# A change to a kernel

A Trainium2 kernel in raw Bass. Each change is traced through the code before it is run; then its result is given, and at the end why.

## The inputs

From the reference program:

~~~python
kernel_name = 'mk_adj_preln_d4_adj_r2_b35f99'
~~~

The reference program's inputs, by name, type and shape:

~~~text
x: float32 [4096, 128]
adj: float32 [4096, 4096]
L0_gnn_W: float32 [128, 128]
L0_gnn_a1: float32 [128]
L0_gnn_a2: float32 [128]
L0_gnn_a_bias: float32 [1]
L1_gnn_t: float32 []
L1_gnn_alpha: float32 []
L1_gnn_beta: float32 []
L2_gnn_inlayer2: float32 [4096, 256]
L2_gnn_W1: float32 [128, 256]
L2_gnn_w2: float32 [128]
L2_gnn_b2: float32 []
L2_gnn_w3: float32 [128]
L2_gnn_b3: float32 []
L3_gnn_W0: float32 [3, 128, 128]
L3_gnn_b0: float32 [128]
L3_gnn_W1: float32 [3, 128, 128]
L3_gnn_b1: float32 [128]
~~~

## The kernel

This version passes the check below. Parts that the changes do not touch are left out, as marked.

~~~python
from contextlib import ExitStack
import concourse.bass as bass
from concourse import mybir
ALU = mybir.AluOpType
ACT = mybir.ActivationFunctionType
AXX = mybir.AxisListType.X
F32 = mybir.dt.float32
F16 = mybir.dt.float16
BF16 = mybir.dt.bfloat16
FP8 = mybir.dt.float8e5
U8 = mybir.dt.uint8
U16 = mybir.dt.uint16
# ... lines 13 to 15 left out
P = 128
CI = 512
IB = CI // P
SUBS = 4
ONE = 32768.0
# ... lines 21 to 23 left out
class Chain:
    def __init__(self, eng, sem):
        self.eng, self.sem, self.n = eng, sem, 0
    def done(self, ins):
        self.n += 1
        ins.then_inc(self.sem, 1)
        self.eng.wait_ge(self.sem, self.n)
class Net:
    def __init__(self, nc, ctx, dram):
        self.nc, self.ctx, self.dram = nc, ctx, dram
        self.phase_sems = []
        self.passed, self.phase = {}, 0
        self.N, self.D = dram["x"].shape
        self.NB = self.N // P
# ... lines 38 to 41 left out
    def sb(self, ctx, name, shape, dt):
        return ctx.enter_context(self.nc.sbuf_tensor(name, shape, dt))
    def ps(self, ctx, name, shape, dt=F32):
        return ctx.enter_context(self.nc.psum_tensor(name, shape, dt))
    def sem(self, name):
        s = self.nc.alloc_semaphore(name=name)
        self.phase_sems.append(s)
        return s
    def met(self, eng):
        key = str(eng.engine)
        if key not in self.passed:
            self.passed[key] = self.sem(f"passed{self.phase}_{len(self.passed)}")
        eng.sem_inc(self.passed[key], 1)
    def phase_end(self):
        self.nc.clear_and_free_semaphores(self.phase_sems)
        self.phase_sems, self.passed, self.phase = [], {}, self.phase + 1
        self.nc.all_engine_barrier()
def wait(eng, sem, value):
    if not (isinstance(value, int) and value <= 0):
        eng.wait_ge(sem, value)
def rotated(eng, last, first, step, head):
    for u in range(first[0]):
        step(0, u, False)
    with eng.Fori(0, last) as cc:
        for u in range(first[0], first[1]):
            step(cc, u, False)
        for u in range(first[0]):
            step(cc + 1, u, False)
            head(cc, u)
    for u in range(first[0], first[1]):
        step(last, u, True)
    for u in range(first[0]):
        head(last, u)
def rows_view(ap):
    return ap.rearrange("(b p) w -> p b w", p=P)
def newton_rsqrt(dve, ch, r, v, tmp):
    ch.done(dve.tensor_tensor(tmp, r, r, ALU.mult))
# ... lines 79 to 90 stand in the diff
    dve.tensor_scalar(mean, mean, 0.5, None, ALU.mult)
    dve.tensor_scalar(var, var, 1.0 / D, EPS, ALU.mult, ALU.add)
    ch.done(dve.tensor_tensor(tmp, tmp, tmp, ALU.mult))
    ch.done(dve.scalar_tensor_tensor(var, tmp, 0.25, var, ALU.mult, ALU.add))
    dve.reciprocal(tmp, var).then_inc(need_root, 1)
    for b in range(NB):
        last = dve.tensor_scalar(h[:, b, :], xt[:, b, :], mean[:, b:b + 1], 0.0, ALU.subtract, ALU.max)
        if b % 4 == 3:
            last.then_inc(centred, 1)
        if b == 7:
# ... lines 101 to 107 stand in the diff
    for b in range(h.shape[1]):
        if b % 4 == 0:
            act.wait_ge(centred, b // 4 + 1)
# ... lines 111 to 116 stand in the diff
    with ExitStack() as c:
        X = net.sb(c, "x_in", [P, NB, D], F32)
        XC = net.sb(c, "x_centred", [P, NB, D], F32)
        W = net.sb(c, "w_gat", [P, D], F32)
        W1 = net.sb(c, "w1_gat2", [P, E2 * D], F32)
        A12 = net.sb(c, "a12", [P, 2], F32)
        W23 = net.sb(c, "w23", [P, 2], F32)
        SC, VC = g["scalars"], g["score_vectors"]
        WT = net.sb(c, "w_gat_T", [P, D], F32)
        TT = net.sb(c, "transposed", [P, 2, 4, P], F32)
        MX = net.sb(c, "absmax", [P, 1], F32)
        MR = net.sb(c, "absmax_all", [P, 1], F32)
        st = net.sb(c, "ln_cols_in", [P, 4, NB], F32)
        ident, H = g["ident"], g["H"]
        pW = net.ps(c, "p_wt", [P, D])
        pV = net.ps(c, "p_vec", [P, 1 + E2, 2])
        pT = net.ps(c, "p_tr", [P, 2, 4, P])
        pS = net.ps(c, "p_scores", [P, NB, 2])
        ld_x, ld_w = net.sem("a_ld_x"), net.sem("a_ld_w")
        id0, id1 = net.sem("a_id0"), net.sem("a_ident")
        ch_s, pc_s = net.sem("a_dve_steps"), net.sem("a_act_steps")
        need_root, root_done = net.sem("a_need_root"), net.sem("a_root_done")
        centred, scaled = net.sem("a_centred"), net.sem("a_scaled")
        wt_ps, wt_sb, vec_ps, vec_sb = (net.sem(n) for n in ("a_wt_ps", "a_wt_sb", "a_vec_ps", "a_vec_sb"))
        h_rdy, tr_ps, tr_sb, tr_used, sc_ps = (net.sem(n) for n in ("a_h", "a_tr_ps", "a_tr_sb", "a_tr_used", "a_sc_ps"))
        mx_rdy, mx_all = net.sem("a_mx"), net.sem("a_mx_all")
        G = NB // 4
        with nc.Block() as block:
            @block.sync
            def _(sp):
                sp.dma_start(X[:, :, :], rows_view(dram["x"])).then_inc(ld_x, 16)
                for dst, src in ((W[:, :], dram["L0_gnn_W"]), (W1[:, :], dram["L2_gnn_W1"]),
                                 (A12[:, 0:1], dram["L0_gnn_a1"].unsqueeze(1)), (A12[:, 1:2], dram["L0_gnn_a2"].unsqueeze(1)),
                                 (W23[:, 0:1], dram["L2_gnn_w2"].unsqueeze(1)), (W23[:, 1:2], dram["L2_gnn_w3"].unsqueeze(1))):
                    sp.dma_start(dst, src).then_inc(ld_w, 16)
                for k, n in enumerate(("L0_gnn_a_bias", "L2_gnn_b2", "L2_gnn_b3", "L1_gnn_alpha", "L1_gnn_beta")):
                    sp.dma_start(SC[:, k:k + 1], dram[n].partition_broadcast(P)).then_inc(ld_w, 16)
            @block.gpsimd
            def _(pool):
# ... lines 156 to 162 left out
            def _(pe):
                pe.wait_ge(id1, 1)
                pe.wait_ge(ld_w, 16 * 11)
                pe.transpose(pW[:, :], W[:, :], ident[:, :]).then_inc(wt_ps, 1)
# ... lines 167 to 171 left out
                def project(n):
                    pe.wait_ge(tr_sb, n + 1)
                    for k in range(4):
                        last = pe.matmul(pS[:, 4 * n + k, :], TT[:, n % 2, k, :], VC[:, 0, :],
                                         start=True, stop=True, skip_group_check=True)
                    last.then_inc(tr_used, 1)
                for n in range(G):
                    pe.wait_ge(scaled, n + 1)
                    if n >= 2:
                        pe.wait_ge(tr_sb, n - 1)
                    for k in range(4):
                        last = pe.transpose(pT[:, n % 2, k, :], H[:, 4 * n + k, 0:D], ident[:, :])
                    last.then_inc(tr_ps, 1)
# ... lines 185 to 188 left out
                project(G - 1)
                pe.wait_ge(tr_used, G)
                pe.nop().then_inc(sc_ps, 1)
            @block.scalar
            def _(act):
# ... lines 194 to 196 left out
                nc.scalar.copy(WT[:, :], pW[:, :]).then_inc(wt_sb, 1)
                act.wait_ge(vec_ps, 1)
                nc.scalar.copy(VC[:, :, :], pV[:, :, :]).then_inc(vec_sb, 1)
                layernorm_scalar_part(act, nc, H[:, :, 0:D], st, need_root, root_done, centred, scaled)
                for n in range(G):
                    act.wait_ge(tr_ps, n + 1)
                    if n >= 2:
                        act.wait_ge(tr_used, n - 1)
                    nc.scalar.copy(TT[:, n % 2, :, :], pT[:, n % 2, :, :]).then_inc(tr_sb, 1)
                act.wait_ge(h_rdy, 1)
                pc.done(nc.scalar.activation(g["sig"][:, :], SC[:, 3:4], ACT.Exp, scale=-1.0))
                pc.done(nc.scalar.activation(g["exp_shift"][:, :], g["zero"][:, :], ACT.Exp,
                                             bias=g["neg_shift"][:, 0:1], scale=g["beta"][:, 0:1]))
            @block.vector
            def _(dve):
# ... lines 212 to 215 left out
                dve.wait_ge(ld_x, 16)
                layernorm_relu(net, dve, ch, X[:, :, :], XC[:, :, :], H[:, :, 0:D], st, need_root, root_done, centred)
                dve.wait_ge(ld_w, 16 * 11)
                ch.done(dve.tensor_scalar(g["neg_shift"][:, :], SC[:, 4:5], 0.0, -1.0, ALU.max, ALU.mult))
                ch.done(dve.tensor_scalar(g["beta"][:, :], SC[:, 4:5], 1.0, None, ALU.mult))
                dve.nop().then_inc(h_rdy, 1)
                dve.wait_ge(pc_s, 2)
                ch.done(dve.tensor_scalar(g["sig"][:, :], g["sig"][:, :], 1.0, None, ALU.add))
                ch.done(dve.reciprocal(g["sig"][:, :], g["sig"][:, :]))
                dve.wait_ge(sc_ps, 1)
                sc = g["score"][0]
                ch.done(dve.tensor_scalar(sc[:, 0, :], pS[:, :, 0], SC[:, 0:1], None, ALU.add))
                ch.done(dve.tensor_scalar(sc[:, 1, :], pS[:, :, 1], 1.0, None, ALU.mult))
                finish_scores(net, g, 0, dve, ch, MX, MR, mx_rdy, mx_all)
def finish_scores(net, g, k, dve, ch, MX, MR, mx_rdy, mx_all):
    sc = g["score"][k]
    ch.done(dve.tensor_scalar(sc[:, 2, :], sc[:, 1, :], g["slope"][k], None, ALU.mult))
    ch.done(dve.tensor_reduce(MX[:, :], sc[:, 1, :], AXX, ALU.max, apply_absolute_value=True))
    dve.nop().then_inc(mx_rdy, 1)
    dve.wait_ge(mx_all, 1)
    ch.done(dve.tensor_scalar(g["lift"][:, k:k + 1], MR[:, :], 1.0, None, ALU.add))
    ch.done(dve.tensor_scalar(sc[:, 3, :], sc[:, 1, :], g["lift"][:, k:k + 1], None, ALU.add))
def transpose_adj(net, g):
    nc, NB, NC, JS, PW = net.nc, net.NB, net.NC, net.JS, net.PW
    RING, TILES = 8, SUBS * IB
# ... lines 241 to 243 left out
    with ExitStack() as c:
# ... lines 245 to 249 left out
        pT = net.ps(c, "p_adjT", [P, 2, JS, P], BF16)
        pM = net.ps(c, "p_max", [P, IB, 2, P])
        pD = net.ps(c, "p_deg", [P, IB])
        E2 = net.dram["L2_gnn_inlayer2"].shape[1] // P
# ... lines 254 to 259 left out
        in2_ld, in2_ps, in2_sb, in2_scores, in2_read = (net.sem(f"b_in2_{n}") for n in ("ld", "ps", "sb", "scores", "read"))
        fin, mx_rdy, mx_all = net.sem("b_finish"), net.sem("b_mx"), net.sem("b_mx_all")
        in2_rows = net.dram["L2_gnn_inlayer2"].rearrange("(c i p) w -> p c i w", p=P, i=IB)
        ld = [net.sem(f"b_ld{k}") for k in range(RING)]
        transposed, staged = net.sem("b_transposed"), net.sem("b_staged")
        stored, kept = net.sem("b_stored"), net.sem("b_kept")
        degs, deg_read = net.sem("b_degrees"), net.sem("b_degree_read")
        maxed, max_ps = net.sem("b_maxed"), net.sem("b_max_ps")
        max_out, id_rdy = net.sem("b_max_out"), net.sem("b_ident16")
        rows = net.dram["adj"].rearrange("(c i p) j -> p c i j", p=P, i=IB)
# ... lines 270 to 280 left out
        with nc.Block() as block:
            @block.sync
            def _(sp):
                def load(cc, t):
                    sp.dma_start(A[:, t % RING, :], rows[:, cc, t % IB, (t // IB) * TC:(t // IB + 1) * TC]
                                 if isinstance(cc, int) else
                                 rows[:, ds(cc, 1), t % IB, (t // IB) * TC:(t // IB + 1) * TC].rearrange("p c j -> p (c j)")
                                 ).then_inc(ld[t % RING], 16)
# ... lines 289 to 303 left out
            def _(pe):
                pe.wait_ge(id_rdy, 1)
                pe.sem_inc(degs, SUBS)
                def tile(cc, t, last_chunk):
                    pe.wait_ge(ld[t % RING], cc * (16 * TILES // RING) + 16 * (t // RING + 1))
# ... lines 309 to 329 left out
                def behind(cc, t):
                    if t == 1:
                        degree(pe, cc, SUBS - 1)
                    if t == 5:
                        pe.wait_ge(max_out, cc + 2)
                        for k in range(2):
                            for i in range(IB):
                                last = pe.transpose(pM[:, i, k, :], MB[:, k, i * P:(i + 1) * P], ident[:, :])
                        last.then_inc(max_ps, 1)
                rotated(pe, NC - 1, (6, TILES), tile, behind)
            @block.scalar
            def _(act):
# ... lines 342 to 345 left out
                with act.Fori(0, NC) as cc:
                    for t in range(TILES):
# ... lines 348 to 354 left out
                        nc.scalar.activation(stage[:, q, :, i * P:(i + 1) * P], pT[:, t % 2, :, :], ACT.Copy,
                                             scale=ONE, saturate=False).then_inc(staged, 1)
                        if t == 5:
                            act.wait_ge(in2_ps, cc + 1)
                            act.wait_ge(in2_scores, cc + 1)
                            nc.scalar.copy(TI[:, :, :, :], pX[:, :, :, :]).then_inc(in2_sb, 1)
            @block.gpsimd
            def _(pool):
# ... lines 363 to 377 left out
            def _(dve):
# ... lines 379 to 384 left out
                def piece(cc, q, last):
# ... lines 386 to 390 left out
                    if q == 2:
                        dve.wait_ge(in2_scores, cc + 2)
                        dve.tensor_scalar(g["score"][1][:, 0, ds(cc * IB, IB)], pS[:, :, 0], g["scalars"][:, 1:2], None, ALU.add)
                        dve.tensor_scalar(g["score"][1][:, 1, ds(cc * IB, IB)], pS[:, :, 1], g["scalars"][:, 2:3], None,
                                          ALU.add).then_inc(in2_read, 1)
# ... lines 396 to 399 left out
                def tops(cc, u):
# ... lines 401 to 404 left out
                    dve.tensor_scalar(g["deg"][:, ds(cc * IB, IB)], pD[:, :], 1.0 / ONE, None,
                                      ALU.mult).then_inc(deg_read, 1)
# ... lines 407 to 409 left out
def running_max(net, dve, cc, jt, score, MA, piece, maxed, credit):
# ... lines 411 to 413 left out
    if jt < 2:
        dve.tensor_scalar(MA[:, jt % 2, :], piece, s, None, ALU.mult).then_inc(maxed, 1)
    else:
        dve.scalar_tensor_tensor(MA[:, jt % 2, :], piece, s, MA[:, jt % 2, :], ALU.mult, ALU.max).then_inc(maxed, 1)
def load_pieces(sp, g, net, arrived, used, per_piece, before=None):
# ... lines 419 to 432 left out
def attend_masked(net, g, m, H, num):
    nc, NB, NC, JS, D = net.nc, net.NB, net.NC, net.JS, net.D
# ... lines 435 to 440 left out
    with ExitStack() as c:
# ... lines 442 to 449 left out
        pH = net.ps(c, f"p_hsum{m}", [P, D + 1])
        names = ("steps", "diag", "rows_ps", "rows_sb", "hsum", "branch", "logit", "exped", "masked", "summed",
                 "acc_read", "out_dma", "ones_set", "out_free")
        (steps, diag, rows_ps, rows_sb, hs, branch, logit, exped, masked, summed,
         acc_read, out_dma, ones_set, out_free) = (net.sem(f"c{m}_{n}") for n in names)
        arrived = [net.sem(f"c{m}_piece{k}") for k in range(SUBS)]
# ... lines 456 to 458 left out
        with nc.Block() as block:
            @block.sync
            def _(sp):
                load_pieces(sp, g, net, arrived, masked, JS // 2)
            @block.gpsimd
            def _(pool):
# ... lines 465 to 472 left out
            def _(pe):
                pe.wait_ge(ones_set, 1)
                def rows(cc):
# ... lines 476 to 479 left out
                def pair(cc, u, last_chunk):
# ... lines 481 to 492 left out
                    if last_chunk:
                        for b in range(0 if u == AHEAD else 2 * u, 2 * u + 2):
                            last = pe.matmul(pH[:, :], ones[:, :], H[:, b, :], start=b == 0, stop=b == NB - 1)
                        if u == PAIRS - 1:
                            last.then_inc(hs, 1)
# ... lines 498 to 500 left out
            def _(act):
                act.sem_inc(acc_read, 1)
                act.sem_inc(out_free, 1)
                def rows(cc):
                    act.wait_ge(rows_ps, cc + 1)
                    net.met(act)
                    nc.scalar.copy(R[:, :, ds(cc * CI, CI)], pR[:, :, :]).then_inc(rows_sb, 1)
# ... lines 508 to 536 left out
            def _(dve):
                ch = Chain(dve, steps)
                dve.memset(ones[:, :], 1.0).then_inc(ones_set, 1)
# ... lines 540 to 545 left out
                def rows(cc):
# ... lines 547 to 552 left out
                def logits(cc, u):
# ... lines 554 to 556 left out
                    for k in range(2):
                        last = dve.scalar_tensor_tensor(T[:, u % RT, k, :], R[:, 0, ds(cc * CI, CI)],
                                                        sc[:, 1, 2 * u + k:2 * u + k + 1], T[:, u % RT, k, :],
                                                        ALU.add, ALU.max)
                    last.then_inc(logit, 1)
                def pair(cc, u, last_chunk):
                    if u + 1 < PAIRS:
                        logits(cc, u + 1)
                    elif not last_chunk:
# ... lines 566 to 570 left out
                    dve.scalar_tensor_tensor(T[:, u % RT, :, :], stage[:, q, k0:k0 + 2, :].bitcast(U8), float(ONE_BYTE),
                                             T[:, u % RT, :, :], ALU.subtract, ALU.min).then_inc(masked, 1)
                    if u == U_DIAG and not last_chunk:
                        rows(cc + 1)
                rows(0)
                logits(0, 0)
                rotated(dve, NC - 1, (AHEAD, PAIRS), pair, lambda cc, u: None)
                dve.wait_ge(hs, 1)
                dve.tensor_copy(g["hsum"][:, :], pH[:, :])
def attend_cosine(net, g, XT, HL, DH, num, maxima_out):
    nc, NB, NC, JS, D = net.nc, net.NB, net.NC, net.JS, net.D
# ... lines 582 to 586 left out
    with ExitStack() as c:
# ... lines 588 to 597 left out
        (cos, exped, prob, hi, lo, summed, acc_read, out_dma, maxed, max_out, max_dma,
         max_free, out_free) = (net.sem(f"d_{n}") for n in names)
        arrived = [net.sem(f"d_piece{k}") for k in range(SUBS)]
        num_rows = num.rearrange("(c i p) w -> p c i w", p=P, i=IB)
        with nc.Block() as block:
            @block.sync
            def _(sp):
                load_pieces(sp, g, net, arrived, summed, JS // 2)
            @block.gpsimd
            def _(pool):
# ... lines 608 to 622 left out
            def _(pe):
                def cosines(cc, u):
                    pe.wait_ge(exped, cc * PAIRS + u + 1)
                    for k in range(2):
                        jt = 2 * u + k
                        for n, (a, b) in enumerate(((0, 0), (0, 1), (1, 0))):
                            last = pe.matmul(pS[:, u % 2, k, :], XT[:, a, jt * P:(jt + 1) * P],
                                             XT[:, b, ds(cc * CI, CI)], start=n == 0, stop=n == 2)
                    last.then_inc(cos, 1)
                def pair(cc, u, last_chunk):
                    if u + 2 < PAIRS:
                        cosines(cc, u + 2)
                    elif not last_chunk:
# ... lines 636 to 642 left out
                    for k in range(2):
                        jt = 2 * u + k
                        for i in range(IB):
                            blk = slice(i * P, (i + 1) * P)
                            adj = stage[:, q, k0 + k, blk]
                            first, end = jt == 0, jt == NB - 1
                            pe.matmul(acc[:, i, 0:WH], PH[:, u % 2, k, blk], HL[:, jt, :],
                                      start=first, stop=end, skip_group_check=True)
                            pe.matmul(acc[:, i, D:WH], PL[:, u % 2, k, blk], HL[:, jt, D:WH],
                                      start=False, stop=end, skip_group_check=True)
                            for part in range(2):
                                last = pe.matmul(acc[:, i, WH:WO], adj, DH[:, part, jt, :],
# ... lines 655 to 660 left out
            def _(act):
# ... lines 662 to 664 left out
                def exps(cc, u):
                    act.wait_ge(cos, cc * PAIRS + u + 1)
                    wait(act, lo, cc * PAIRS + u - 1)
                    nc.scalar.activation(E[:, u % 2, :, :], pS[:, u % 2, :, :], ACT.Exp, bias=g["neg_shift"][:, 0:1],
                                         scale=g["beta"][:, 0:1]).then_inc(exped, 1)
                def pair(cc, u, last_chunk):
# ... lines 671 to 674 left out
                    nc.scalar.copy(PH[:, u % 2, :, :], E[:, u % 2, :, :]).then_inc(hi, 1)
                    if 1 <= u < PAIRS - 1:
                        exps(cc, u + 1)
                    elif u > 0 and not last_chunk:
# ... lines 679 to 686 left out
            def _(dve):
                dve.sem_inc(maxed, NB)
                dve.sem_inc(max_out, 1)
                def probs(cc, u):
# ... lines 691 to 695 left out
                    dve.scalar_tensor_tensor(E[:, u % 2, :, :], E[:, u % 2, :, :], g["exp_shift"][:, 0:1],
                                             stage[:, q, k0:k0 + 2, :], ALU.subtract, ALU.mult).then_inc(prob, 1)
# ... lines 698 to 704 left out
                        dve.wait_ge(maxed, cc * NB + 2 * NB)
                        dve.wait_ge(max_free, cc + 1)
                        dve.tensor_tensor(MB[:, :], MA[:, 0, :], MA[:, 1, :], ALU.max).then_inc(max_out, 1)
                def pair(cc, u, last_chunk):
                    if u == 1:
                        probs(cc, 1)
                    maxima(cc, u)
                    dve.wait_ge(hi, cc * PAIRS + u + 1)
                    dve.tensor_tensor(PL[:, u % 2, :, :], E[:, u % 2, :, :], PH[:, u % 2, :, :],
                                      ALU.subtract).then_inc(lo, 1)
                    if 1 <= u < PAIRS - 1:
                        probs(cc, u + 1)
                    elif u > 0 and not last_chunk:
                        probs(cc + 1, 0)
                def take(cc, u):
                    dve.wait_ge(summed, cc * PAIRS + PAIRS)
                    dve.wait_ge(out_free, cc + 1)
                    dve.tensor_scalar(O[:, 2:4, :], acc[:, 2:4, 0:WO], 1.0 / ONE, None, ALU.mult).then_inc(acc_read, 1)
                probs(0, 0)
                rotated(dve, NC - 1, (TAKE, PAIRS), pair, take)
def update(net, g, kind, NUM, X, x_src, num, x_dst, XT=None, HL=None, DH=None, HT=None, NT=None,
           maxima=None):
    nc, NB, D = net.nc, net.NB, net.D
    full = [P, NB, D]
# ... lines 729 to 735 stand in the diff
        pT = net.ps(c, f"p_up_t{kind}", [P, 2, 4, P])
        pW = net.ps(c, f"p_up_w{kind}", [P, 2, 4, P])
        if kind == 0:
            ones = net.sb(c, "ones_up", [P, P], F32)
# ... lines 740 to 748 stand in the diff
            def _(sp):
                rows = rows_view(num)
                if kind == 1:
                    sp.dma_start(NUM[:, :, :], rows[:, :, D:2 * D + 1]).then_inc(ld, 16)
                    sp.dma_start(XC, rows[:, :, 0:D]).then_inc(ld_lo, 16)
                    sp.dma_start(DH[:, :, :], rows[:, :, 2 * D + 1:3 * D + 1]).then_inc(ld_dif, 16)
                else:
                    sp.dma_start(NUM[:, :, :], rows).then_inc(ld, 16)
                sp.dma_start(X[:, :, :], rows_view(x_src)).then_inc(ld_x, 16)
                if kind == 1:
                    sp.dma_start(MX[:, :], maxima).then_inc(ld_mx, 16)
                if kind == 0:
                    sp.dma_start(W[:, :], net.dram["L0_gnn_W"]).then_inc(ld_x, 16)
                sp.wait_ge(xdone, 1)
                sp.dma_start(rows_view(x_dst), X[:, :, :]).then_inc(xout, 16)
                sp.wait_ge(xout, 16)
# ... lines 765 to 843 stand in the diff
                        dve.wait_ge(tr_ps, n + 1)
                        dve.tensor_reduce(g["top"][1][:, 4 * n:4 * n + 4], pT[:, n % 2, :, :], AXX,
                                          ALU.max).then_inc(turned, 1)
                else:
                    for n in range(G):
                        dve.wait_ge(told, n + 1)
                        dve.tensor_tensor(NT[:, 1, 4 * n:4 * n + 4, :], h[:, 4 * n:4 * n + 4, :],
                                          NT[:, 0, 4 * n:4 * n + 4, :], ALU.subtract)
            @block.tensor
            def _(pe):
                def turn(n, first, src, freed, need):
                    if n >= 2:
                        pe.wait_ge(freed, need + n - 1)
                    for k in range(4):
# ... lines 858 to 866 stand in the diff
                            if n >= 3:
                                pe.wait_ge(w_read, n - 2)
                            for k in range(4):
                                last = pe.matmul(pW[:, (n - 1) % 2, k, :], TT[:, (n - 1) % 2, k, :], W[:, :],
                                                 start=True, stop=True, skip_group_check=True)
                            last.then_inc(w_ps, 1)
                    pe.wait_ge(ones_set, 1)
                    for n in range(G):
                        pe.wait_ge(scaled, n + 1)
# ... lines 876 to 883 stand in the diff
                    for n in range(G):
                        turn(n, 0, lambda b: MX[:, b * P:(b + 1) * P], turned, 0)
                elif kind == 2:
                    for n in range(G):
                        pe.wait_ge(scaled, n + 1)
                        turn(n, 0, lambda b: h[:, b, :], tr_sb, 0)
# ... lines 890 to 920 stand in the diff
                        nc.scalar.copy(NT[:, 0, 4 * n:4 * n + 4, :], h[:, 4 * n:4 * n + 4, :]).then_inc(told, 1)
                        act.wait_ge(tr_ps, n + 1)
                        nc.scalar.copy(HT[:, 4 * n * P:4 * (n + 1) * P],
                                       pT[:, n % 2, :, :].rearrange("p k i -> p (k i)")).then_inc(tr_sb, 1)
def chebyshev(net, g, layer, W, B, HT, NT, N2, x_src, out):
    nc, NB, NC, JS, D = net.nc, net.NB, net.NC, net.JS, net.D
    stage, ident = g["stage"], g["ident"]
    with ExitStack() as c:
        T1 = net.sb(c, f"cheb_t{layer}", [P, 2, CI], F32)
        EX = net.sb(c, f"cheb_e{layer}", [P, 2, CI], F32)
        XR = net.sb(c, f"cheb_x{layer}", [P, IB, D], F32)
        pA = net.ps(c, f"p_prod{layer}", [P, 2, CI])
        pN = net.ps(c, f"p_nat{layer}", [P, IB, P])
        pO = net.ps(c, f"p_out{layer}", [P, CI])
        NAMES = ("used", "t1", "nat", "nat_hi", "nat_lo", "part", "part_read", "z", "ex", "xin", "y", "ynat", "xout",
                 "steps")
        sems = [{n: net.sem(f"e{layer}{product}_{n}") for n in NAMES} for product in range(2)]
        def programs(product):
            (used, t1, nat, nat_hi, nat_lo, part, part_read, zs, ex, xin, ys, ynat, xout, steps) = (sems[product][n] for n in NAMES)
            first = sems[0]
            arrived = [net.sem(f"e{layer}{product}_piece{k}") for k in range(SUBS)]
            SRC = NT if product == 0 else N2
            final = product == 1 and layer == 1
            xr_in = x_src.rearrange("(c i p) w -> p c i w", p=P, i=IB)
# ... lines 945 to 948 left out
            def pool_part(pool):
                if final:
                    with pool.Fori(0, NC) as cc:
# ... lines 952 to 955 left out
                        pool.dma_start(xr_out[:, ds(cc, 1), :, :].rearrange("p c i w -> p (c i) w"),
                                       XR[:, :, :]).then_inc(xout, 16)
                        pool.wait_ge(xout, cc * 16 + 16)
                    pool.wait_ge(xout, NC * 16)
            def pe_part(pe):
# ... lines 961 to 981 left out
                def behind(pp, u):
                    if u == 0:
                        weights(pp * 2 + 1, 1)
                    if u == 2 and final:
                        rows_back(pp * 2 + 1)
                def weights(cc, half):
                    pe.wait_ge(t1, cc + 3)
                    if product == 0:
# ... lines 990 to 994 left out
                        pe.matmul(pO[:, :], W[:, 0, :], HT[:, ds(cc * CI, CI)], start=True, stop=False)
                        pe.matmul(pO[:, :], W[:, 1, :], T1[:, half, :], start=False, stop=True).then_inc(part, 1)
                    else:
                        pe.wait_ge(part_read, cc + 1)
                        pe.matmul(pO[:, :], W[:, 2, :], T1[:, half, :], start=True, stop=True).then_inc(part, 1)
# ... lines 1000 to 1004 left out
                rotated(pe, NC // 2 - 1, (3, 2 * SUBS), piece, behind)
            def act_part(act):
# ... lines 1007 to 1010 left out
                with act.Fori(0, NC // 2) as pp:
                    for half in range(2):
# ... lines 1013 to 1016 left out
                        if product == 0:
                            act.wait_ge(nat, cc + 1)
                            net.met(act)
                            nc.scalar.copy(N2[:, 0, ds(cc * IB, IB), :], pN[:, :, :]).then_inc(nat_hi, 1)
# ... lines 1021 to 1023 left out
            def dve_part(dve):
# ... lines 1025 to 1028 left out
                with dve.Fori(0, NC) as cc:
                    cols = ds(cc * CI, CI)
                    if product == 0:
                        dve.wait_ge(nat_hi, cc + 1)
                        dve.tensor_tensor(N2[:, 1, ds(cc * IB, IB), :], pN[:, :, :], N2[:, 0, ds(cc * IB, IB), :],
                                          ALU.subtract).then_inc(nat_lo, 1)
                        dve.wait_ge(part, cc + 3)
                        dve.tensor_copy(HT[:, cols], pO[:, :]).then_inc(part_read, 1)
                    else:
                        dve.wait_ge(ys, cc + 1)
                        dve.wait_ge(part, cc + 3)
                        dve.scalar_tensor_tensor(EX[:, 1, :], pO[:, :], B, HT[:, cols], ALU.add, ALU.add).then_inc(part_read, 1)
# ... lines 1041 to 1048 left out
                        dve.scalar_tensor_tensor(dst, EX[:, 0, :], -1.0, EX[:, 1, :], ALU.add, ALU.add).then_inc(ys, 1)
                        if final:
                            dve.wait_ge(xin, cc * 16 + 16)
                            dve.wait_ge(nat, cc + 1)
                            dve.tensor_tensor(XR[:, :, :], XR[:, :, :], pN[:, :, :], ALU.add).then_inc(ynat, 1)
            return sp_part, pool_part, pe_part, act_part, dve_part
        first_product, second_product = programs(0), programs(1)
        with nc.Block() as block:
            @block.sync
            def _(sp):
# ... lines 1059 to 1061 left out
            def _(pool):
                second_product[1](pool)
            @block.tensor
            def _(pe):
# ... lines 1066 to 1068 left out
            def _(act):
# ... lines 1070 to 1072 left out
            def _(dve):
                first_product[4](dve)
                second_product[4](dve)
def rescale(net, g, W, HT, NT):
    nc, NB, NC, D = net.nc, net.NB, net.NC, net.D
    with ExitStack() as c:
        T = net.sb(c, "scaled", [P, 2, CI], F32)
        S = net.sb(c, "scales", [P, 2], F32)
        pN = net.ps(c, "p_scaled", [P, 2, IB, P])
        steps, sc, nat, hi, lo = (net.sem(f"f_{n}") for n in ("steps", "scaled", "nat", "hi", "lo"))
        def low_part(dve, n):
            blocks = slice(n * IB, (n + 1) * IB)
            dve.wait_ge(hi, n + 1)
            dve.tensor_tensor(NT[:, 1, blocks, :], pN[:, n % 2, :, :], NT[:, 0, blocks, :], ALU.subtract).then_inc(lo, 1)
        with nc.Block() as block:
            @block.vector
            def _(dve):
                ch = Chain(dve, steps)
                ch.done(dve.tensor_reduce(S[:, 0:1], HT[:, :], AXX, ALU.max, apply_absolute_value=True))
                ch.done(dve.tensor_scalar(S[:, 0:1], S[:, 0:1], 1e-30, 0.125, ALU.max, ALU.mult))
                ch.done(dve.reciprocal(S[:, 1:2], S[:, 0:1]))
                ch.done(dve.tensor_scalar(W[:, :, :], W[:, :, :], S[:, 0:1], None, ALU.mult))
                for n in range(NC):
                    cols = slice(n * CI, (n + 1) * CI)
# ... lines 1097 to 1104 left out
            def _(pe):
# ... lines 1106 to 1113 left out
            def _(act):
                for n in range(NC):
                    act.wait_ge(nat, n + 1)
                    nc.scalar.copy(NT[:, 0, n * IB:(n + 1) * IB, :], pN[:, n % 2, :, :]).then_inc(hi, 1)
def cheb_weights(net, WL, BL):
    nc = net.nc
    ld, steps = net.sem("w_ld"), net.sem("w_steps")
    with nc.Block() as block:
        @block.sync
        def _(sp):
            for n in range(2):
                sp.dma_start(WL[n][:, :, :], net.dram[f"L3_gnn_W{n}"].rearrange("k d f -> d k f")).then_inc(ld, 16)
                sp.dma_start(BL[n][:, :], net.dram[f"L3_gnn_b{n}"].unsqueeze(1)).then_inc(ld, 16)
        @block.vector
        def _(dve):
            ch = Chain(dve, steps)
            dve.wait_ge(ld, 64)
# ... lines 1131 to 1133 left out
def gnn_stack(nc, dram, out):
    with ExitStack() as ctx:
        net = Net(nc, ctx, dram)
        N, D, NB, NC = net.N, net.D, net.NB, net.NC
# ... lines 1138 to 1149 left out
        num = nc.dram_tensor("weighted_sums", [N, D + 1], F32, kind="Internal").ap()
# ... lines 1151 to 1160 left out
        with ExitStack() as c:
            HL = net.sb(c, "h_lo_hi", [P, NB, 2 * D + 1], F16)
            XT = net.sb(c, "unit_rows_T", [P, 2, N], F16)
            DH = net.sb(c, "dis_h", [P, 2, NB, D], F16)
            with ExitStack() as c2:
                NUM = net.sb(c2, "num0", [P, NB, D + 1], F32)
                X = DH.rearrange("p a b d -> p (a b d)").bitcast(F32).rearrange("p (b d) -> p b d", b=NB)
# ... lines 1168 to 1171 left out
        with ExitStack() as c:
            H = net.sb(c, "num1", [P, NB, D + 1], F32)
            with ExitStack() as c2:
                X = net.sb(c2, "x1", [P, NB, D], F32)
# ... lines 1176 to 1180 left out
        with ExitStack() as c:
# ... lines 1182 to 1187 left out
            with ExitStack() as c2:
                NUM = net.sb(c2, "num2", [P, NB, D + 1], F32)
                X = net.sb(c2, "x2", [P, NB, D], F32)
# ... lines 1191 to 1202 left out
def kernel(**inputs):
# ... lines 1204 to 1208 left out
    arrays, dram = {}, {}
    for name in _INS:
# ... lines 1211 to 1214 left out
        dram[name] = nc.dram_tensor(f"in_{name}_dram", a.shape, _mybir.dt.from_np(a.dtype), kind="ExternalInput").ap()
# ... lines 1216 to 1219 left out
~~~

## The check

Each version is built for the chip and then run in the instruction-level simulator with its race detector on. The run must end, and the outputs must be finite and agree with the reference within bounds. A version can fail by a data race, a semaphore race, a deadlock, NaN or inf, wrong values, a read of memory that it has not written, or a refusal by the build. The simulator fills memory that was never written with NaN and refuses most reads of bytes that still belong to an earlier tile. The race detector takes semaphore waits and drains, with what follows from them, as order. Queue order serves between TensorE's matmuls and transposes, except in the row-tile case below; on another engine it does not order a compute instruction's write after an earlier compute instruction's read, whatever the distance. It also counts as data races, when nothing orders them, two engines on one PSUM bank and 32-partition quadrant, reads included; two matmuls from different row tiles of one tiling mode into one bank and quadrant; and two Pool instructions in which different Q7 cores both read or both write the same 16 partitions, the cores being counted from each operand's start partition. A wait on an engine's compute instruction covers its earlier compute instructions. Most reads of SBUF or PSUM bytes last written under another tensor's name are refused, padding included.

## Change 1, to the kernel above

~~~diff
--- before.py
+++ after.py
@@ -79,12 +79,13 @@
     ch.done(dve.tensor_tensor(tmp, tmp, v, ALU.mult))
     ch.done(dve.tensor_scalar(tmp, tmp, -0.5, 1.5, ALU.mult, ALU.add))
     ch.done(dve.tensor_tensor(r, r, tmp, ALU.mult))
-def layernorm_relu(net, dve, ch, xt, xc, h, st, need_root, root_done, centred):
+def layernorm_relu(net, dve, ch, xt, xc, h, st, need_root, root_done, centred, have_stats=False):
     nc, NB, D = net.nc, net.NB, net.D
     mean, var, r, tmp = st[:, 0, :], st[:, 1, :], st[:, 2, :], st[:, 3, :]
-    for b in range(NB):
-        last = nc.vector.bn_stats(xc[:, b, 0:6], xt[:, b, :])
-    ch.done(last)
+    if not have_stats:
+        for b in range(NB):
+            last = nc.vector.bn_stats(xc[:, b, 0:6], xt[:, b, :])
+        ch.done(last)
     dve.tensor_tensor(mean, xc[:, :, 1], xc[:, :, 4], ALU.add)
     dve.tensor_tensor(tmp, xc[:, :, 1], xc[:, :, 4], ALU.subtract)
     ch.done(dve.tensor_tensor(var, xc[:, :, 2], xc[:, :, 5], ALU.add))
@@ -101,7 +102,7 @@
             dve.wait_ge(root_done, 1)
             newton_rsqrt(dve, ch, r, var, tmp)
             dve.nop().then_inc(need_root, 1)
-def layernorm_scalar_part(act, nc, h, st, need_root, root_done, centred, scaled):
+def layernorm_scalar_part(act, nc, h, st, need_root, root_done, centred, scaled, behind=None):
     act.wait_ge(need_root, 1)
     nc.scalar.activation(st[:, 2, :], st[:, 3, :], ACT.Sqrt).then_inc(root_done, 1)
     act.wait_ge(need_root, 2)
@@ -111,6 +112,8 @@
         last = nc.scalar.activation(h[:, b, :], h[:, b, :], ACT.Copy, scale=st[:, 2, b:b + 1])
         if b % 4 == 3:
             last.then_inc(scaled, 1)
+            if behind:
+                behind(b // 4)
 def setup(net, g):
     nc, dram, NB, D = net.nc, net.dram, net.NB, net.D
     E2 = dram["L2_gnn_inlayer2"].shape[1] // P
@@ -729,7 +732,7 @@
     XC = g["stage"].rearrange("p q k i -> p (q k i)").bitcast(F32).rearrange("p (b d) -> p b d", b=NB)
     h, ident = NUM[:, :, 0:D], g["ident"]
     with ExitStack() as c:
-        st = net.sb(c, f"ln_cols{kind}", [P, 4, NB], F32)
+        st = net.sb(c, f"ln_cols{kind}", [P, 8, NB], F32)
         W = net.sb(c, f"w_up{kind}", [P, D], F32) if kind == 0 else None
         TT = net.sb(c, f"tt_up{kind}", [P, 2, 4, P], F32) if kind == 0 else None
         MX = net.sb(c, "maxima_in", [P, net.N], F32) if kind == 1 else None
@@ -740,9 +743,10 @@
             pH = net.ps(c, "p_hsum_up", [P, D])
         names = ("ld", "ld_x", "ld_lo", "ld_mx", "ld_dif", "steps", "act_steps", "att", "tr_ps", "tr_sb", "tr_sb2", "w_ps", "w_read", "need_root",
                  "root_done", "xdone", "xout", "ask", "told", "turned", "centred", "scaled", "ones_set",
-                 "hsum", "spread")
+                 "hsum", "spread", "inverse", "high", "unit", "dis_h")
         (ld, ld_x, ld_lo, ld_mx, ld_dif, steps, act_steps, att, tr_ps, tr_sb, tr_sb2, w_ps, w_read, need_root, root_done, xdone, xout,
-         ask, told, turned, centred, scaled, ones_set, hs, spread) = (net.sem(f"u{kind}_{n}") for n in names)
+         ask, told, turned, centred, scaled, ones_set, hs, spread, inverse, high,
+         unit, dis_h) = (net.sem(f"u{kind}_{n}") for n in names)
         G = NB // 4
         with nc.Block() as block:
             @block.sync
@@ -765,79 +769,95 @@
             @block.vector
             def _(dve):
                 ch = Chain(dve, steps)
-                e, rz = st[:, 0, :], st[:, 1, :]
+                e, rz, nsq, dg = (st[:, k, :] for k in (4, 5, 6, 7))
+                r, tmp = st[:, 2, :], st[:, 3, :]
+                four = [slice(4 * n, 4 * n + 4) for n in range(G)]
                 if kind == 0:
                     dve.memset(ones[:, :], 1.0).then_inc(ones_set, 1)
-                dve.wait_ge(ld, 16)
+                    ch.done(dve.tensor_scalar(dg, g["deg"][:, :], 1.0, None, ALU.max))
+                    dve.reciprocal(g["dis"][:, :], dg).then_inc(ask, 1)
+                    dve.wait_ge(told, 1)
+                    newton_rsqrt(dve, ch, g["dis"][:, :], dg, tmp)
                 if kind == 1:
+                    dve.wait_ge(ld, 16)
                     dve.wait_ge(ld_lo, 16)
                     ch.done(dve.tensor_scalar(g["hsum"][:, :], g["hsum"][:, :], g["exp_shift"][:, 0:1], None, ALU.mult))
                     ch.done(dve.tensor_tensor(h, h, XC, ALU.add))
                     ch.done(dve.tensor_tensor(NUM[:, :, :], NUM[:, :, :],
                                               g["hsum"][:, :].unsqueeze(1).to_broadcast([P, NB, D + 1]), ALU.add))
-                else:
-                    ch.done(dve.tensor_scalar(e, g["deg"][:, :], 0.5, None, ALU.is_lt))
-                    for b in range(NB):
-                        last = dve.scalar_tensor_tensor(NUM[:, b, :], g["hsum"][:, 0:D + 1], e[:, b:b + 1], NUM[:, b, :],
-                                                        ALU.mult, ALU.add)
-                    ch.done(last)
-                ch.done(dve.reciprocal(rz, NUM[:, :, D]))
-                wide = rz.unsqueeze(2).to_broadcast(full)
-                if kind != 1:
-                    dve.wait_ge(ld_x, 32 if kind == 0 else 16)
-                if kind == 0:
-                    ch.done(dve.tensor_tensor(XC, h, wide, ALU.mult))
-                    dve.nop().then_inc(att, 1)
-                    for n in range(G):
-                        dve.wait_ge(w_ps, n + 1)
-                        last = dve.tensor_tensor(X[:, 4 * n:4 * n + 4, :], X[:, 4 * n:4 * n + 4, :], pW[:, n % 2, :, :],
-                                                 ALU.add)
-                        last.then_inc(w_read, 1)
-                    dve.wait_ge(w_read, G)
-                elif kind == 1:
-                    ch.done(dve.tensor_tensor(XC, h, wide, ALU.mult))
+                    ch.done(dve.reciprocal(rz, NUM[:, :, D]))
+                    ch.done(dve.tensor_tensor(XC, h, rz.unsqueeze(2).to_broadcast(full), ALU.mult))
                     dve.wait_ge(ld_x, 16)
                     ch.done(dve.scalar_tensor_tensor(X[:, :, :], XC, g["sig"][:, 0:1], X[:, :, :], ALU.mult, ALU.add))
                     dve.wait_ge(spread, 1)
                     ch.done(dve.tensor_tensor(X[:, :, :], X[:, :, :], DH[:, :, :], ALU.add))
                 else:
-                    ch.done(dve.tensor_tensor(XC, h, wide, ALU.mult))
-                    ch.done(dve.tensor_tensor(X[:, :, :], X[:, :, :], XC, ALU.add))
+                    ch.done(dve.tensor_scalar(e, g["deg"][:, :], 0.5, None, ALU.is_lt))
+                    dve.wait_ge(ld, 16)
+                    def softmax_rows(n):
+                        for b in range(4 * n, 4 * n + 4):
+                            last = dve.scalar_tensor_tensor(NUM[:, b, :], g["hsum"][:, :], e[:, b:b + 1], NUM[:, b, :],
+                                                            ALU.mult, ALU.add)
+                        ch.done(last)
+                        dve.reciprocal(rz[:, four[n]], NUM[:, four[n], D]).then_inc(inverse, 1)
+                    def residual(n):
+                        if kind == 0:
+                            dve.wait_ge(w_ps, n + 1)
+                            rows = pW[:, n % 2, :, :]
+                        else:
+                            dve.wait_ge(att, n + 1)
+                            rows = XC[:, four[n], :]
+                        dve.tensor_tensor(X[:, four[n], :], X[:, four[n], :], rows, ALU.add).then_inc(w_read, 1)
+                        dve.wait_ge(w_read, n + 1)
+                        for b in range(4 * n, 4 * n + 4):
+                            last = nc.vector.bn_stats(XC[:, b, 0:6], X[:, b, :])
+                        ch.done(last)
+                    for n in range(G + 2):
+                        if n < G:
+                            softmax_rows(n)
+                        if n == 2:
+                            dve.wait_ge(ld_x, 32 if kind == 0 else 16)
+                        if n >= 2:
+                            residual(n - 2)
                 if kind != 0:
                     dve.nop().then_inc(xdone, 1)
-                layernorm_relu(net, dve, ch, X[:, :, :], XC, h, st, need_root, root_done, centred)
+                layernorm_relu(net, dve, ch, X[:, :, :], XC, h, st, need_root, root_done, centred, have_stats=kind != 1)
                 if kind == 0:
-                    nsq, tmp, r = st[:, 0, :], st[:, 1, :], st[:, 2, :]
-                    ch.done(dve.tensor_scalar(st[:, 3, :], g["deg"][:, :], 1.0, None, ALU.max))
-                    ch.done(dve.reciprocal(g["dis"][:, :], st[:, 3, :]))
-                    dve.wait_ge(told, 1)
-                    ch.done(dve.tensor_reduce(nsq, XC, AXX, ALU.add))
+                    less = dg[:, 0:1]
+                    ch.done(dve.tensor_scalar(less, g["sig"][:, :], -1.0, -1.0, ALU.mult, ALU.add))
+                    for n in range(G):
+                        dve.wait_ge(scaled, n + 1)
+                        for b in range(4 * n, 4 * n + 4):
+                            dve.scalar_tensor_tensor(XC[:, b, :], h[:, b, :], 1.0, h[:, b, :], ALU.mult, ALU.mult,
+                                                     accum_out=nsq[:, b:b + 1])
+                        last = dve.scalar_tensor_tensor(X[:, four[n], :], h[:, four[n], :], less, X[:, four[n], :],
+                                                        ALU.mult, ALU.add)
+                    last.then_inc(xdone, 1)
+                    dve.wait_ge(xdone, 1)
                     ch.done(dve.tensor_scalar(nsq, nsq, COS_EPS * COS_EPS, None, ALU.max))
-                    ch.done(dve.reciprocal(tmp, nsq))
-                    dve.nop().then_inc(ask, 1)
-                    dve.wait_ge(told, 3)
+                    dve.reciprocal(tmp, nsq).then_inc(ask, 1)
+                    for n in range(G):
+                        dve.wait_ge(high, n + 1)
+                        dve.tensor_tensor(HL[:, four[n], 0:D], h[:, four[n], :], HL[:, four[n], D:2 * D], ALU.subtract)
+                    dve.memset(HL[:, :, 2 * D:2 * D + 1], 1.0)
+                    dve.wait_ge(told, 2)
                     newton_rsqrt(dve, ch, r, nsq, tmp)
-                    newton_rsqrt(dve, ch, g["dis"][:, :], st[:, 3, :], tmp)
-                    ch.done(dve.tensor_tensor(XC, h, r.unsqueeze(2).to_broadcast(full), ALU.mult))
-                    dve.nop().then_inc(att, 1)
+                    for n in range(G):
+                        dve.tensor_tensor(XC[:, four[n], :], h[:, four[n], :],
+                                          r[:, four[n]].unsqueeze(2).to_broadcast([P, 4, D]), ALU.mult).then_inc(unit, 1)
+                    for n in range(G + 1):
+                        if n < G:
+                            dve.wait_ge(tr_sb, G + n + 1)
+                            dve.tensor_tensor(XT[:, 1, 4 * n * P:4 * (n + 1) * P],
+                                              pT[:, n % 2, :, :].rearrange("p k i -> p (k i)"),
+                                              XT[:, 0, 4 * n * P:4 * (n + 1) * P], ALU.subtract).then_inc(turned, 1)
+                        if n >= 1:
+                            dve.wait_ge(spread, n)
+                            dve.tensor_tensor(DH[:, 1, four[n - 1], :], XC[:, four[n - 1], :], DH[:, 0, four[n - 1], :],
+                                              ALU.subtract)
                     dve.wait_ge(hs, 1)
-                    ch.done(dve.tensor_copy(g["hsum"][:, 0:D], pH[:, :]))
+                    dve.tensor_copy(g["hsum"][:, 0:D], pH[:, :])
                     dve.memset(g["hsum"][:, D:D + 1], float(net.N))
-                    ch.done(dve.tensor_scalar(tmp[:, 0:1], g["sig"][:, :], -1.0, -1.0, ALU.mult, ALU.add))
-                    ch.done(dve.scalar_tensor_tensor(X[:, :, :], h, tmp[:, 0:1], X[:, :, :], ALU.mult, ALU.add))
-                    dve.nop().then_inc(xdone, 1)
-                    dve.wait_ge(told, 4)
-                    dve.tensor_tensor(HL[:, :, 0:D], h, HL[:, :, D:2 * D], ALU.subtract)
-                    dve.memset(HL[:, :, 2 * D:2 * D + 1], 1.0)
-                    for n in range(G):
-                        dve.wait_ge(tr_sb, G + n + 1)
-                        dve.tensor_tensor(XT[:, 1, 4 * n * P:4 * (n + 1) * P], pT[:, n % 2, :, :].rearrange("p k i -> p (k i)"),
-                                          XT[:, 0, 4 * n * P:4 * (n + 1) * P], ALU.subtract).then_inc(turned, 1)
-                    dve.wait_ge(turned, G)
-                    ch.done(dve.tensor_tensor(XC, h, g["dis"][:, :].unsqueeze(2).to_broadcast(full), ALU.mult))
-                    dve.nop().then_inc(ask, 1)
-                    dve.wait_ge(told, 5)
-                    dve.tensor_tensor(DH[:, 1, :, :], XC, DH[:, 0, :, :], ALU.subtract)
                 elif kind == 1:
                     dve.memset(NUM[:, :, D:D + 1], 1.0)
                     for n in range(G):
@@ -858,9 +878,9 @@
                         last = pe.transpose(pT[:, n % 2, k, :], src(4 * n + k), ident[:, :])
                     last.then_inc(tr_ps, 1)
                 if kind == 0:
-                    pe.wait_ge(att, 1)
                     for n in range(G + 1):
                         if n < G:
+                            pe.wait_ge(att, n + 1)
                             turn(n, 0, lambda b: XC[:, b, :], tr_sb, 0)
                         if n >= 1:
                             pe.wait_ge(tr_sb, n)
@@ -876,8 +896,8 @@
                         for b in range(4 * n, 4 * n + 4):
                             last = pe.matmul(pH[:, :], ones[:, :], h[:, b, :], start=b == 0, stop=b == NB - 1)
                     last.then_inc(hs, 1)
-                    pe.wait_ge(att, 2)
                     for n in range(G):
+                        pe.wait_ge(unit, n + 1)
                         turn(n, 1, lambda b: XC[:, b, :], turned, 0)
                 elif kind == 1:
                     pe.wait_ge(ld_mx, 16)
@@ -890,31 +910,43 @@
             @block.scalar
             def _(act):
                 if kind == 0:
-                    for n in range(G):
-                        act.wait_ge(tr_ps, n + 1)
-                        if n >= 2:
-                            act.wait_ge(w_ps, n - 1)
-                        nc.scalar.copy(TT[:, n % 2, :, :], pT[:, n % 2, :, :]).then_inc(tr_sb, 1)
+                    act.wait_ge(ask, 1)
+                    nc.scalar.activation(g["dis"][:, :], g["dis"][:, :], ACT.Sqrt).then_inc(told, 1)
+                if kind != 1:
+                    for n in range(G + 1):
+                        if n < G:
+                            act.wait_ge(inverse, n + 1)
+                            for b in range(4 * n, 4 * n + 4):
+                                last = nc.scalar.activation(XC[:, b, :], h[:, b, :], ACT.Copy, scale=st[:, 5, b:b + 1])
+                            last.then_inc(att, 1)
+                        if n >= 1 and kind == 0:
+                            act.wait_ge(tr_ps, n)
+                            if n >= 3:
+                                act.wait_ge(w_ps, n - 2)
+                            nc.scalar.copy(TT[:, (n - 1) % 2, :, :], pT[:, (n - 1) % 2, :, :]).then_inc(tr_sb, 1)
                 if kind == 1:
                     act.wait_ge(ld_dif, 16)
                     for b in range(NB):
                         last = nc.scalar.activation(DH[:, b, :], DH[:, b, :], ACT.Copy, scale=g["dis"][:, b:b + 1])
                     last.then_inc(spread, 1)
-                layernorm_scalar_part(act, nc, h, st, need_root, root_done, centred, scaled)
+                def high_half(n):
+                    act.wait_ge(scaled, n + 1)
+                    nc.scalar.copy(HL[:, 4 * n:4 * n + 4, D:2 * D], h[:, 4 * n:4 * n + 4, :]).then_inc(high, 1)
+                layernorm_scalar_part(act, nc, h, st, need_root, root_done, centred, scaled,
+                                      behind=high_half if kind == 0 else None)
                 if kind == 0:
-                    act.wait_ge(scaled, G)
-                    nc.scalar.activation(XC, h, ACT.Square).then_inc(told, 1)
-                    act.wait_ge(ask, 1)
-                    nc.scalar.activation(st[:, 2, :], st[:, 1, :], ACT.Sqrt).then_inc(told, 1)
-                    nc.scalar.activation(g["dis"][:, :], g["dis"][:, :], ACT.Sqrt).then_inc(told, 1)
-                    nc.scalar.copy(HL[:, :, D:2 * D], h).then_inc(told, 1)
+                    act.wait_ge(ask, 2)
+                    nc.scalar.activation(st[:, 2, :], st[:, 3, :], ACT.Sqrt).then_inc(told, 1)
+                    act.wait_ge(xout, 16)
                     for n in range(G):
                         act.wait_ge(tr_ps, G + n + 1)
                         nc.scalar.copy(XT[:, 0, 4 * n * P:4 * (n + 1) * P],
                                        pT[:, n % 2, :, :].rearrange("p k i -> p (k i)")).then_inc(tr_sb, 1)
-                    act.wait_ge(ask, 2)
-                    act.wait_ge(xout, 16)
-                    nc.scalar.copy(DH[:, 0, :, :], XC).then_inc(told, 1)
+                        for b in range(4 * n, 4 * n + 4):
+                            last = nc.scalar.activation(XC[:, b, :], h[:, b, :], ACT.Copy, scale=g["dis"][:, b:b + 1])
+                        last.then_inc(dis_h, 1)
+                        act.wait_ge(dis_h, n + 1)
+                        nc.scalar.copy(DH[:, 0, 4 * n:4 * n + 4, :], XC[:, 4 * n:4 * n + 4, :]).then_inc(spread, 1)
                 elif kind == 2:
                     for n in range(G):
                         act.wait_ge(scaled, n + 1)
~~~

### Trace

1. Hunks in order.
   - `layernorm_relu` gains `have_stats`, which skips the `bn_stats` loop.
   - `layernorm_scalar_part` gains `behind`, called after each `scaled` increment.
   - `update`: `st` grows from 4 to 8 column rows; new semaphores `inverse`, `high`, `unit`, `dis_h`.
   - DVE: `dis` is computed first in kind 0; kinds 0 and 2 run groups of four blocks through `softmax_rows` and `residual`; the `ld_x` wait moves to trip n == 2. The kind 0 tail is grouped, over `XC`, `X`, `HL`, `XT`, `DH`, `hsum`.
   - PE: `att` is waited per group and `unit` per group.
   - ACT: performs the division into `XC`, the `TT` copies, `HL` high halves, `XT` high, and `XC` and `DH` per group.

2. Opening exchange, kind 0. DVE finishes `dg` through `ch.done`, writes `dis` with `reciprocal(...).then_inc(ask, 1)`, then `wait_ge(told, 1)`. ACT waits `ask` 1 and writes the square root with `told` 1. `newton_rsqrt` follows with a wait at every step. Its `tmp` is row 3 and `dg` is row 7, so nothing overlaps. Both directions are ordered.

3. Columns. `e` is row 4, `rz` row 5, `nsq` row 6, `dg` row 7. ACT reads `st[:, 5, b:b + 1]` after `inverse` n+1, carried by the reciprocal of group n. The `NUM` writes of that group finished under `ch.done(last)` before that reciprocal. Closed.

4. Softmax and product pipeline, kind 0, by trips.
   - DVE n=0: `softmax_rows(0)`, inverse 1. n=1: inverse 2. n=2: inverse 3, then the `ld_x` wait, then `residual(0)` waits `w_ps` 1.
   - ACT n=0: scales group 0, att 1. n=1: att 2, waits `tr_ps` 1, copies to `TT[0]`, tr_sb 1.
   - PE n=0: att 1, transposes group 0 into `pT[0]`. n=1: att 2, transposes group 1, waits `tr_sb` 1, multiplies `TT[0]` by `W`, w_ps 1.
   No wait loops back: `w_ps` 1 needs only inverse 2. At a middle trip, DVE n=3 waits `w_ps` 2; PE's trip 2 needs att 3, hence inverse 3, already given. PE's trip 3 needs `w_read` 1, given by `residual(0)`. At the last trips, DVE n=G+1 waits `w_ps` G, which PE gives on trip G with `w_read` G-2 met. No deadlock.

5. Slots. ACT writes `TT[(n-1)%2]` for n >= 3 after `w_ps` n-2, so group n-3 has been multiplied. PE writes `pT[n%2]` after `tr_sb` n-1, so group n-2 has been copied. `pW[(n-1)%2]` waits `w_read` n-2, so group n-3 has been added. Each half is one 2 KiB bank, so PE and its reader stay on different banks. Closed.

6. Who loads `W` before its first read by PE? SP issues `NUM` with `ld`, `X` with `ld_x`, then `sp.dma_start(W[:, :], net.dram["L0_gnn_W"]).then_inc(ld_x, 16)`. Before the change PE stood on `pe.wait_ge(att, 1)`, and that increment was made by DVE after `dve.wait_ge(ld_x, 32 if kind == 0 else 16)`. So `W` was covered through DVE.
   Now `att` comes from ACT, which waits `inverse` and not `ld_x`. DVE gives inverse 1, 2 and 3 before its `if n == 2: dve.wait_ge(ld_x, ...)`. The chain to the first `pe.matmul(pW[:, 0, k, :], TT[:, 0, k, :], W[:, :], ...)` is `ld` 16, inverse 2, att 2, `tr_ps` 1, `tr_sb` 1. None contains `ld_x`.

7. Could PE have its own `ld_x` wait? The printed PE lines run without a gap from `def turn` through the diff's context to the matmul: `att`, `turn` (only `freed` for n >= 2), `tr_sb` n, `w_read` for n >= 3. None is on `ld_x`. Does `ld` 16 imply `W`? `NUM` is issued earlier than `W`, and the Trainium skill's DMA page says even the same queue gives no completion order. For groups 0 and 1 no edge exists on any schedule: group 1's matmul on trip 2 waits att 3, given from inverse 3, also before the wait. Group 2's matmul waits `w_read` 1, which follows the `ld_x` wait. The DMA write of `W` and the TensorE reads of it are unordered.

8. Stats. `residual` waits `w_read` n+1 on its own add, then `bn_stats` writes `XC[:, b, 0:6]`. PE's transposes of that `XC` group precede the matmul counted by `w_ps` n+1, so they are covered. In kind 2, DVE's read of `XC` is covered by the same `w_read` wait, and ACT's write by `att` n+1. Kind 2 uses no `W`, and its `X` is touched only after `ld_x`.

9. Kind 0 tail. DVE's accumulating squares and `X` update follow `scaled` n+1; `less` overwrites a `dg` column that Newton finished reading. `xdone` is waited before `nsq` is read. ACT's `HL` high half follows `scaled`, and DVE's low half follows `high`. Newton on `r` follows `told` 2. `unit` lets PE read `XC`; ACT rewrites group n after `tr_ps` G+n+1. `DH` overlays `X`, and ACT waits `xout` 16 before writing it; DVE's half follows `spread`. `pT` in the second pass is freed by `turned`, after both ACT's and DVE's reads. All close.

10. Ranking. The missing order on `W` (steps 6 and 7) is the only fault found and exists on every schedule. If the simulated transfer has not landed at the read, the same hole could show as a read of unwritten memory; with the race detector on, unordered access to `W` is the forecast form. Expected failure: a data race between the load of `W` and the first two groups' matmuls in `update` kind 0.

Verdict before the run: it fails with a data race (chance of passing: 5 in 100).

### Result

The version failed with a data race.

~~~text
RaceCondition: Single-core race (core 0)
READ(w_up0) without proper synchronization with prior op WRITE(w_up0) that updates u0_ld_x to 32, but this READ only waited on u0_ld_x >= 0 since its last clear or decrement (192 increments before that are not counted). The prior op is SDMA packets on HWDGE queue of SP (qSPDynamicHW) engines 0,1,2,3,4,5,6,7,8,9,10,11,12,13,14,15 (#182 on engine 0).
Prior Instruction I-2963 :  SP DMACopy out=[dt.float32@w_up0_set:[[128, 128], [1, 128]]] in=[dt.float32@in_L0_gnn_W_dram_set:[[128, 128], [1, 128]]] queue=qSPDynamicHW mode=Copy oob_is_err=True cce_op=AluOpType.bypass single_packet=False ant_dge_precooked=True  update:S[u0_ld_x]+=16
Current Instruction I-3287 :  PE Matmult wait:S[u0_tr_sb]>=1 out=[dt.float32@p_up_w0_set:[[1024, 128], [1, 128]]] in=[dt.float32@w_up0_set:[[128, 128], [1, 128]], dt.float32@tt_up0_set:[[1024, 128], [1, 128]]] start_tensor_calc=True stop_tensor_calc=True tile_size=(128, 128) tile_position=(0, 0) 
~~~

## Trying a fix

Steps 6 and 7 found this: SP's copy I-2963 raises `u0_ld_x` to 32, and PE's matmul I-3287, behind only `u0_tr_sb` >= 1, reads `w_up0`. A repair must put a wait for 32 on PE before its first use of `W`.

~~~diff
--- before.py
+++ after.py
@@ -879,4 +879,5 @@
                     last.then_inc(tr_ps, 1)
                 if kind == 0:
+                    pe.wait_ge(ld_x, 32)
                     for n in range(G + 1):
                         if n < G:
~~~

Only the loads of `X` and `W` raise `ld_x` in kind 0, so 32 proves that both landed before any matmul reads `W`. SP issues them without waiting on PE, so no cycle forms, and no semaphore or byte is added. The remaining risk is a second fault hidden behind this one, in the regrouped tail over `XC`, `DH` and `HL`; its printed waits all close, so passing is likely. Chance of passing: 87 in 100.

The patched version passed the check.

The pass confirms that the count of 32 supplies the missing order; the patched version was not run on a chip. The fault is mended with more order than needed: the first transposes read neither `W` nor `X`, yet now stand behind both loads. "must put a wait for 32 on PE" is too strong: a semaphore for `W` alone would do.

## Why change 1 failed

Before the change PE waited for `att`, which DVE raised only behind its own `ld_x` wait for 32, so `W` was covered through DVE. Now ACT raises `att` behind `inverse`, and DVE gives the first three `inverse` increments before that wait.

The deciding rule is the Trainium skill's, in its DMA page: the ordering a kernel author has is the completion semaphore, whose full increment shows that the data has landed, and a shared queue does not order completions. The missing order is real on a chip too: the product could use stale weights if the transfer were late (not run).

The trace in hindsight. The forecast was right, and steps 6 and 7 decided it. The message names the first group's matmul. The same gap for group 1 follows from the code, as step 7 says; group 2 is covered by `w_read` 1. Step 10 left open a read of unwritten memory; the result settles that the race was reported instead. The pass of the patched version agrees with steps 2 to 5, 8 and 9, which closed the other hand-offs. No second fault showed.

To carry over. When a semaphore's increment moves to another engine, or the wait in front of it moves later, list every load that the old chain covered for each waiter, and find for each a new path from that load's own semaphore to its first reader.
